# Two-layer graph transformer with mixture-of-experts and recurrent feed-forward layers

A Trainium2 kernel in raw Bass, and a series of changes to it. Each change is traced through the code, then its result is given.

The kernel keeps all node rows in `x_sb` and runs attention and feed-forward layers over them, with one instruction stream per engine and explicit semaphores between the streams. `recurrent_ffn` makes 30 iterations over 16 chunks of 8 tiles. In each slot the Tensor engine forms a product (in the first iteration a transpose) in `p_y`, the Scalar engine applies Tanh, the Vector engine mixes, the Scalar engine applies Silu into `g`, and a transpose into `p_gt` feeds the Vector engine's statistics. For each group of four chunks, `newton` builds `rstd` in small steps on the Vector engine, every step after the first waiting on the count in `s_nw`. `transpose_rstd` then places `rstd` in `p_rt`, the Scalar engine copies it to `rstd_row`, and GpSimd multiplies `g` by the spread rows in `rb` before the next iteration's product.

## The inputs

The reference program's inputs, by name, type and shape:

~~~text
x: float32 [128, 128, 128]
adj: int32 [128, 128, 128]
L0_gnn_Wq: float32 [128, 128]
L0_gnn_bq: float32 [128]
L0_gnn_Wk: float32 [128, 128]
L0_gnn_bk: float32 [128]
L0_gnn_Wv: float32 [128, 128]
L0_gnn_bv: float32 [128]
L0_gnn_Wo: float32 [128, 128]
L0_gnn_bo: float32 [128]
L0_gnn_gamma: float32 [128]
L0_gnn_beta: float32 [128]
L0_ffn_router_w: float32 [8, 128]
L0_ffn_w1: float32 [8, 128, 128]
L0_ffn_b1: float32 [8, 128]
L0_ffn_w2: float32 [8, 128, 128]
L0_ffn_b2: float32 [8, 128]
L1_gnn_Wq: float32 [128, 128]
L1_gnn_Wk: float32 [128, 128]
L1_gnn_Wv: float32 [128, 128]
L1_gnn_Wo: float32 [128, 128]
L1_gnn_bo: float32 [128]
L1_ffn_ln_w: float32 [128]
L1_ffn_ln_b: float32 [128]
L1_ffn_W: float32 [128, 128]
L1_ffn_b: float32 [128]
~~~

## The kernel

This version passes the check below. Parts that the changes do not touch are left out, as marked.

~~~python
import numpy as np
from contextlib import ExitStack
from concourse import bass, mybir
F32 = mybir.dt.float32
BF16 = mybir.dt.bfloat16
I32 = mybir.dt.int32
F32R = mybir.dt.float32r
ALU = mybir.AluOpType
ACT = mybir.ActivationFunctionType
AX = mybir.AxisListType
P = 128
EPS = 1e-5
MASKED = -2.0 ** 100
def graph_attention(nc, env, tag, x_sb, adj, weights, heads, transposed, normed, masked_op, mask_on_vector,
                    N_GRAPHS=128, x_in=None):
    D = P // heads
    HU = 4
    UG = heads // HU
    QG = 4
    NU = QG * UG
    QUADS = N_GRAPHS // QG
    TOTAL = QUADS * NU
    SCALE = float(np.float32(D) ** np.float32(-0.5))
    Q_SCALE, EXP_SCALE = (1.0, SCALE) if np.log2(SCALE) % 1 == 0 else (SCALE, 1.0)
    assert normed or Q_SCALE == 1.0
    VW = D + 1
    QUAD = QG * P
    FIRST_KEYS = 0 if UG == 1 else 1
    KEY_SLOTS = NU - 2 - FIRST_KEYS
    NORM_SLOTS = (NU // 2, NU // 2) if UG == 1 else (NU - 3, NU - 2)
    with ExitStack() as ctx:
        sb = lambda n, s, d=F32: ctx.enter_context(nc.sbuf_tensor(tag + n, s, d))
        pb = lambda n, s, d=F32: ctx.enter_context(nc.psum_tensor(tag + n, s, d))
        sem = lambda n: ctx.enter_context(nc.semaphore(tag + n))
# ... lines 35 to 118 left out
        def live(q, limit):
            return not isinstance(q, int) or 0 <= q < limit
        def wait(eng, s, value):
            if not isinstance(value, int) or value > 0:
                eng.wait_ge(s, value)
        def quads(eng, body):
            for j in (-1, 0, 1):
                body(j, 0)
                body(j, 1)
            with eng.Fori(2, QUADS // 2 - 1) as j:
                body(j, 0)
                body(j, 1)
            for j in (QUADS // 2 - 1, QUADS // 2):
                body(j, 0)
                body(j, 1)
# ... lines 134 to 136 left out
        def unit(k, u, ahead):
            return k + (u + ahead) // NU, (u + ahead) % NU
# ... lines 139 to 144 left out
        with nc.Block() as block:
# ... lines 146 to 170 left out
            def _(pool):
# ... lines 172 to 180 left out
                def body(j, par):
                    k = 2 * j + par
                    if live(k + 2, QUADS):
                        pool.wait_ge(s_var, k + 3)
                        nc.gpsimd.tensor_tensor(rstd[:], var[:], minus_half[:, 0:QG], ALU.pow).then_inc(s_rstd, 1)
                    if normed and live(k - 2, QUADS):
                        x_quad = x_sb[:, bass.ds((k - 2) * QG, QG), :]
                        pool.wait_ge(s_fn, k - 1)
                        nc.gpsimd.tensor_tensor(proj_n[:], proj_n[:], quad_row(gamma), ALU.mult).then_inc(s_fp, 1)
                        pool.wait_ge(s_fp, 2 * (k - 2) + 1)
                        nc.gpsimd.tensor_tensor(proj_n[:], proj_n[:], quad_row(beta), ALU.add).then_inc(s_fp, 1)
                        pool.wait_ge(s_fp, 2 * (k - 2) + 2)
                        nc.gpsimd.tensor_tensor(x_quad, x_quad, proj_n[:], ALU.add).then_inc(s_done, 1)
                    if live(k + 2, QUADS):
                        pool.wait_ge(s_adj[par], 16 * (j + 2))
                        wait(pool, mask_used, (k + 1) * NU)
                    if normed and live(k - 1, QUADS):
                        pool.wait_ge(s_fvar, k)
                        nc.gpsimd.tensor_tensor(rstd_o[:], var_o[:], minus_half[:, 0:QG], ALU.pow).then_inc(s_frstd, 1)
                    if not normed and live(k - 1, QUADS):
                        x_quad = x_sb[:, bass.ds((k - 1) * QG, QG), :]
                        pool.wait_ge(s_fin, k)
                        nc.gpsimd.tensor_tensor(x_quad, x_quad, quad_row(out_bias), ALU.add).then_inc(s_done, 1)
                    if live(k + 2, QUADS):
                        nc.gpsimd.tensor_scalar(mask[:, par], adj_in[:, par], 0.0, MASKED, masked_op,
# ... lines 206 to 209 left out
            def _(dve):
                chain = [0]
                def link(ins):
                    chain[0] += 1
                    ins.then_inc(s_prep, 1)
                    dve.wait_ge(s_prep, chain[0])
                dve.wait_ge(s_w, n_weights)
# ... lines 217 to 227 left out
                def stats_x(k):
                    if x_in is not None:
                        piece = [i for i in range(len(s_x)) if isinstance(k, int) and pieces[i] <= k < pieces[i + 1]]
                        dve.wait_ge(s_x[piece[0] if piece else -1], 16)
                    wait(dve, s_xn, k)
                    for g in range(0, QG, 2):
                        last = nc.vector.bn_stats(stats[:, g // 2].rearrange("p a s -> p (a s)"),
                                                  x_sb[:, bass.ds(k * QG + g, 2), :].rearrange("p a c -> p c a"))
                    last.then_inc(s_ln, 1)
                    dve.wait_ge(s_ln, k + 1)
                    nc.vector.tensor_scalar(var[:].rearrange("p (g a) -> p g a", a=2), stats[:, :, :, 2],
                                            1.0 / P, EPS, ALU.mult, ALU.add).then_inc(s_var, 1)
                def normalise_x(k, half):
                    dve.wait_ge(s_rstd, k + 1)
                    wait(dve, s_xt, k)
                    for g in range(half * QG // 2, (half + 1) * QG // 2):
                        last = nc.vector.tensor_scalar(xn[:, g, :], x_sb[:, k * QG + g, :], stats[:, g // 2, g % 2, 1:2],
                                                       rstd[:, g:g + 1], ALU.subtract, ALU.mult)
                    if half:
                        last.then_inc(s_xn, 1)
                def keys(k, par, some):
                    if some[0] == 0:
                        dve.wait_ge(s_kt, k + 1)
                        wait(dve, s_s, (k - 1) * NU)
                    for h in some:
                        last = nc.vector.tensor_scalar(k_heads[:, par, :, h, :], k_t[:].rearrange("p (g m) -> p g m", g=QG),
                                                       head_mask[:, h:h + 1], None, ALU.mult)
                    if some[-1] == heads - 1:
                        last.then_inc(s_k, 1)
                def add_mask(k, par, u):
                    n, b, g = k * NU + u, u % 2, u // UG
                    dve.wait_ge(s_s, n + 1)
                    if u == 0:
                        dve.wait_ge(s_mask, k + 1)
                    wait(dve, s_exp, n - 1)
                    nc.vector.tensor_tensor(masked[:, b], p_s[:, b], mask[:, par, g:g + 1, :].broadcast_to([P, HU, P]),
                                            ALU.add).then_inc(s_masked, 1)
                def maximum(k, u):
                    n, b = k * NU + u, u % 2
                    dve.wait_ge(s_masked if mask_on_vector else s_s, n + 1)
                    nc.vector.tensor_reduce(out=row_max[:, b], in_=scores_src[:, b], axis=AX.X,
                                            op=ALU.max).then_inc(s_max, 1)
                def scale_maximum(k, u):
                    n, b = k * NU + u, u % 2
                    dve.wait_ge(s_max, n + 1)
                    wait(dve, s_exp, n - 1)
                    nc.vector.tensor_scalar(neg_max[:, b], row_max[:, b], -EXP_SCALE, None, ALU.mult).then_inc(s_neg, 1)
                def invert_sums(k, u):
                    dve.wait_ge(s_pv, k * NU + u + 1)
                    nc.vector.reciprocal(rden[:], p_pv[:, :, D]).then_inc(s_rden, 1)
                def normalise(k, u):
                    h0 = (u % UG) * HU
                    dve.wait_ge(s_rden, k * NU + u + 1)
                    if u % UG == 0:
                        wait(dve, s_ct, k * QG + u // UG - 1)
                    dst = context[:, u // UG % 2, h0 * D:(h0 + HU) * D]
                    nc.vector.tensor_tensor(dst.rearrange("p (h c) -> p h c", h=HU), p_pv[:, :, 0:D],
                                            rden[:].rearrange("p (h a) -> p h a", a=1).broadcast_to([P, HU, D]),
                                            ALU.mult).then_inc(s_norm, 1)
                def take_projection(k):
                    dve.wait_ge(s_o, (k + 1) * QG)
                    if not normed:
                        x_quad = x_sb[:, bass.ds(k * QG, QG), :]
                        nc.vector.tensor_tensor(x_quad, x_quad, p_o[:], ALU.add).then_inc(s_fin, 1)
                        return
                    wait(dve, s_fn, k)
                    nc.vector.tensor_tensor(proj[:], p_o[:], quad_row(out_bias), ALU.add).then_inc(s_fin, 1)
                    dve.wait_ge(s_fin, k + 1)
                    for g in range(0, QG, 2):
# ... lines 297 to 300 left out
                    nc.vector.tensor_scalar(var_o[:].rearrange("p (g a) -> p g a", a=2), stats_o[:, :, :, 2],
                                            1.0 / P, EPS, ALU.mult, ALU.add).then_inc(s_fvar, 1)
                def normalise_projection(k):
                    dve.wait_ge(s_frstd, k + 1)
                    wait(dve, s_done, k)
                    for g in range(QG):
                        last = nc.vector.tensor_scalar(proj_n[:, g, :], proj[:, g, :], stats_o[:, g // 2, g % 2, 1:2],
                                                       rstd_o[:, g:g + 1], ALU.subtract, ALU.mult)
                    last.then_inc(s_fn, 1)
# ... lines 310 to 344 left out
            def _(pe):
# ... lines 346 to 366 left out
                def transpose_prob(n, b):
                    pe.wait_ge(s_exp, n + 1)
                    wait(pe, s_ptc, n)
                    for h in range(HU):
                        last = nc.tensor.transpose(p_pt[:, h, :], prob[:, b, h, :], ident[:])
                    last.then_inc(s_tr, 1)
# ... lines 373 to 382 left out
                def transpose_context(k, u):
                    graph = k * QG + u // UG
                    pe.wait_ge(s_norm, k * NU + u + 1)
                    wait(pe, s_ctc, graph)
                    nc.tensor.transpose(p_ct[:], context[:, u // UG % 2, :], ident[:]).then_inc(s_ct, 1)
                def project(k, u):
                    g = u // UG
                    pe.wait_ge(s_ctc, k * QG + g + 1)
                    if g == 0:
                        wait(pe, s_fin, k)
                    nc.tensor.matmul(p_o[:, g, :], context_t[:, g % 2, :], w_o[:], start=True, stop=True).then_inc(s_o, 1)
# ... lines 394 to 431 left out
                def exponentials(k, u):
                    n = k * NU + u
                    act.wait_ge(s_neg, n + 1)
                    wait(act, s_tr, n - 1)
                    for h in range(HU):
                        last = nc.scalar.activation(prob[:, u % 2, h, :], scores_src[:, u % 2, h, :], ACT.Exp,
                                                    bias=neg_max[:, u % 2, h:h + 1], scale=EXP_SCALE)
                    last.then_inc(s_exp, 1)
# ... lines 440 to 479 left out
def mixture_ffn(nc, env, x_sb, router_w, w1, b1, w2, b2, N_TILES=128):
    E = 8
    GT = 4
    GROUP = GT * P
    GROUPS = N_TILES // GT
    TOTAL = GROUPS * E
    GONE = -3.0e38
    with ExitStack() as ctx:
        sb = lambda n, s, d=F32: ctx.enter_context(nc.sbuf_tensor("m_" + n, s, d))
        pb = lambda n, s, d=F32: ctx.enter_context(nc.psum_tensor("m_" + n, s, d))
        sem = lambda n: ctx.enter_context(nc.semaphore("m_" + n))
# ... lines 491 to 559 left out
        def live(q, limit):
            return not isinstance(q, int) or 0 <= q < limit
        def wait(eng, s, value):
            if not isinstance(value, int) or value > 0:
                eng.wait_ge(s, value)
        def groups(eng, body):
            body(-2, 0)
            body(-1, 1)
            body(0, 0)
            body(1, 1)
            with eng.Fori(1, GROUPS // 2 - 1) as j:
                body(2 * j, 0)
                body(2 * j + 1, 1)
            body(GROUPS - 2, 0)
            body(GROUPS - 1, 1)
        per_tile = lambda t: t.rearrange("p (g a) -> p g a", a=1).broadcast_to([P, GT, E])
        p_rows = p_lg[:].rearrange("p g e -> p (g e)")[:, 0:2 * E]
        ROUTE = 11
        with nc.Block() as block:
            @block.sync
            def _(sp):
                sp.dma_start(rows_in[0:E, :], router_w).then_inc(s_w, 16)
                sp.dma_start(rows_in[E:2 * E, :], b1).then_inc(s_w, 16)
                sp.dma_start(w1_sb[:], w1.rearrange("e c f -> c e f")).then_inc(s_w, 16)
                sp.dma_start(w2_sb[:], w2.rearrange("e f d -> f e d")).then_inc(s_w, 16)
                sp.wait_ge(s_b2z, 1)
                for t in range(GT):
                    sp.dma_start(b2_blocks[t * E:(t + 1) * E, t, :], b2).then_inc(s_w, 16)
                sp.wait_ge(s_w, 16 * 8)
            @block.gpsimd
            def _(pool):
                nc.gpsimd.memset(b2_blocks[:], 0.0).then_inc(s_b2z, 1)
                nc.gpsimd.memset(euler[:], float(np.e)).then_inc(s_const, 1)
                nc.gpsimd.memset(ones[:], 1.0).then_inc(s_const, 1)
                nc.gpsimd.memset(minus_one[:], -1.0).then_inc(s_const, 1)
                for e in range(E):
                    nc.gpsimd.memset(index[:, :, e], float(e - E)).then_inc(s_const, 1)
                pool.wait_ge(s_const, E + 3)
                def body(k, par):
                    if live(k + 2, GROUPS):
                        pool.wait_ge(s_var, k + 3)
                        nc.gpsimd.tensor_tensor(rstd[:], var[:], minus_half[:, 0:GT], ALU.pow).then_inc(s_rstd, 1)
                    if live(k + 1, GROUPS):
                        g = k + 1
                        pool.wait_ge(s_gap, g + 1)
                        nc.gpsimd.tensor_tensor(ratio[:], euler[:], gap[:], ALU.pow).then_inc(s_share, 1)
                        pool.wait_ge(s_share, 6 * g + 1)
                        nc.gpsimd.tensor_tensor(total[:], ratio[:], ones[:], ALU.add).then_inc(s_share, 1)
                        pool.wait_ge(s_share, 6 * g + 2)
                        nc.gpsimd.tensor_tensor(share[:, 0], total[:], minus_one[:], ALU.pow).then_inc(s_share, 1)
# ... lines 610 to 617 left out
                        wait(pool, s_ct, g - 1)
                        nc.gpsimd.tensor_tensor(combine[:, 1 - par], weighted[:, 0], weighted[:, 1], ALU.add).then_inc(s_comb, 1)
                    if live(k + 2, GROUPS):
                        g = k + 2
                        x_group = x_sb[:, bass.ds(g * GT, GT), :]
                        pool.wait_ge(s_xn, g + 1)
                        nc.gpsimd.tensor_tensor(x_group, x_group, xn[:], ALU.add).then_inc(s_xadd, 1)
                groups(pool, body)
            @block.vector
            def _(dve):
# ... lines 628 to 668 left out
                def body(k, par):
                    for e in range(E):
                        n = k * E + e
                        if e == 0 and live(k + 2, GROUPS):
# ... lines 673 to 679 left out
                            nc.vector.tensor_scalar(var[:].rearrange("p (t a) -> p t a", a=2), stats[:, :, :, 2],
                                                    1.0 / P, EPS, ALU.mult, ALU.add).then_inc(s_var, 1)
                        if e >= 6 and live(k + 2, GROUPS):
                            g = k + 2
# ... lines 684 to 714 left out
                        if e == 5 and live(k, GROUPS):
                            dve.wait_ge(s_b2, k + 1)
                            dve.wait_ge(s_acc, n + 1)
                            x_group = x_sb[:, bass.ds(k * GT, GT), :]
                            nc.vector.tensor_tensor(x_group, x_group, p_b2[:], ALU.add).then_inc(s_b2a, 1)
                groups(dve, body)
            @block.tensor
            def _(pe):
                pe.wait_ge(s_w, 16 * 8)
                nc.tensor.transpose(p_rows, rows_in[:], ident[0:2 * E, 0:2 * E]).then_inc(s_rt, 1)
                pe.wait_ge(s_cols, 1)
                pe.wait_ge(s_w1, 2)
                def hidden_product(k, par, e):
                    n = k * E + e
                    if e == 0:
                        pe.wait_ge(s_lo, k + 1)
                    wait(pe, s_gelu, n - 1)
                    nc.tensor.matmul(p_h[:, e % 2, :], w1_lo[:, e, :], xt_hi[:, par, :], start=True, stop=False)
                    nc.tensor.matmul(p_h[:, e % 2, :], w1_hi[:, e, :], xt_lo[:, par, :], start=False, stop=False)
                    nc.tensor.matmul(p_h[:, e % 2, :], w1_hi[:, e, :], xt_hi[:, par, :],
                                     start=False, stop=True).then_inc(s_h, 1)
                def output_product(k, e):
                    n = k * E + e
                    pe.wait_ge(s_gelu, n + 1)
                    wait(pe, s_acc, n - 1)
                    for t in range(GT):
                        last = nc.tensor.matmul(p_y[:, e % 2, t, :], hidden[:, e % 2, t * P:(t + 1) * P],
                                                w2_sb[:, e, :], start=True, stop=True)
                    last.then_inc(s_y, 1)
                def body(k, par):
                    g = k + 1
                    for e in range(E):
# ... lines 747 to 753 left out
                        if e == 0 and live(g, GROUPS):
                            pe.wait_ge(s_xn, g + 1)
                            wait(pe, s_xtc, g)
                            for t in range(GT):
                                last = nc.tensor.transpose(p_xt[:, t * P:(t + 1) * P], xn[:, t, :], ident[:])
                            last.then_inc(s_xt, 1)
                        if e == 1 and live(g, GROUPS):
# ... lines 761 to 766 left out
                        if e == 1 and live(k, GROUPS):
                            pe.wait_ge(s_comb, k + 1)
                            wait(pe, s_ctc, k)
                            nc.tensor.transpose(p_ct[:], combine[:, par].rearrange("p g e -> p (g e)"),
                                                ident[:]).then_inc(s_ct, 1)
                        if e == 2 and live(k, GROUPS):
                            pe.wait_ge(s_ctc, k + 1)
# ... lines 774 to 777 left out
            def _(act):
                act.wait_ge(s_cols, 1)
                def gelu(k, e):
                    n = k * E + e
                    act.wait_ge(s_h, n + 1)
                    wait(act, s_y, n - 1)
                    nc.scalar.activation(hidden[:, e % 2, :], p_h[:, e % 2, :], ACT.Gelu,
                                         bias=cols[:, 1, e:e + 1]).then_inc(s_gelu, 1)
                def body(k, par):
                    g = k + 1
                    for e in range(E):
                        if e < E - 1:
                            if live(k, GROUPS):
                                gelu(k, e + 1)
                        elif live(g, GROUPS):
                            gelu(g, 0)
                        if e == 0 and live(g, GROUPS):
                            act.wait_ge(s_xt, g + 1)
                            wait(act, s_h, (g - 1) * E)
                            wait(act, s_lg, g - 1)
                            wait(act, s_lo, g - 1)
                            nc.scalar.copy(xt_hi[:, 1 - par, :], p_xt[:])
                            nc.scalar.copy(xn_t[:, 1 - par, :], p_xt[:]).then_inc(s_xtc, 1)
                        if e == 1 and live(g, GROUPS):
                            act.wait_ge(s_lg, g + 1)
                            wait(act, s_comb, g)
                            nc.scalar.copy(logits[:], p_lg[:]).then_inc(s_lgc, 1)
                        if e == 1 and live(k, GROUPS):
                            act.wait_ge(s_ct, k + 1)
                            wait(act, s_b2, k)
                            nc.scalar.copy(combine_t[:], p_ct[:]).then_inc(s_ctc, 1)
                groups(act, body)
def recurrent_ffn(nc, env, x_sb, out_dram, ln_w, ln_b, w_dram, b_dram, N_TILES=128, ITERS=30):
    CT, UT, UNITS = 8, 4, 2
    CHUNK, UNIT = CT * P, UT * P
    CHUNKS = N_TILES // CT
    GC = 4
    GROUPS = CHUNKS // GC
    GTILES = GC * CT
    SLOTS = ITERS * CHUNKS
    ALL_GROUPS = ITERS * GROUPS
    CHAIN, XCHAIN = 11, 12
    MAGIC = 1597463007.0
    OUTS = 4
    with ExitStack() as ctx:
        sb = lambda n, s, d=F32: ctx.enter_context(nc.sbuf_tensor("d_" + n, s, d))
        pb = lambda n, s, d=F32: ctx.enter_context(nc.psum_tensor("d_" + n, s, d))
        sem = lambda n: ctx.enter_context(nc.semaphore("d_" + n))
        ident = env["ident"]
        row_dram = nc.dram_tensor("d_rstd_rows", [2, GTILES, P], F32).ap()
        w_rows = sb("w_rows", [P, P])
        w_centred = sb("w_centred", [P, P])
        w_main = sb("w_main", [P, P])
        lnw_bc = sb("lnw_bc", [P, P])
        lnb_bc = sb("lnb_bc", [P, P])
        bias_rep = sb("bias_rep", [P, P])
        bias_bc = sb("bias_bc", [P, P])
        row_sum = sb("row_sum", [P, 1])
        bias = sb("bias", [P, 1])
        b_col = sb("b_col", [P, 1])
        th = sb("th", [P, 2, CHUNK])
        g = sb("g", [P, CHUNKS, CHUNK])
        rb = sb("rb", [P, 2 * GC, CHUNK])
        stats = sb("stats", [P, 2, GTILES // 2, 2, 3])
        rstd = sb("rstd", [P, GTILES])
        rstd_row = sb("rstd_row", [GTILES, 2, P])
        stats_x = sb("stats_x", [P, GROUPS, GTILES // 2, 2, 3])
        rstd_x = sb("rstd_x", [P, GROUPS, GTILES])
        shift_x = sb("shift_x", [P, GROUPS, GTILES])
        out_sb = sb("out_sb", [P, OUTS, UNIT])
        p_y = pb("p_y", [P, 2, CHUNK])
        p_gt = pb("p_gt", [P, CHUNK])
        p_row = pb("p_row", [P, UNIT])
        p_nw = pb("p_nw", [P, UNIT])
        p_rt = p_row[0:GTILES, 0:P]
        v, work, v_x, work_x = (p_nw[:, n * GTILES:(n + 1) * GTILES] for n in range(4))
        s_load = sem("weights_loaded")
        s_prep = sem("prep_chain")
        s_prep_pe = sem("prep_transposed")
        s_xst = sem("x_stats_ready")
        s_xnw = sem("x_newton_chain")
        s_xn = sem("xn_ready")
        s_y = sem("product_ready")
        s_th = sem("tanh_ready")
        s_u = sem("u_ready")
        s_g = sem("g_ready")
        s_gt = sem("g_transposed")
        s_bn = sem("stats_ready")
        s_nw = sem("newton_chain")
        s_rt = sem("rstd_transposed")
        s_row = sem("row_ready")
        s_dw = [sem(f"row_stored_{n}") for n in range(2)]
        s_rb = [sem(f"row_spread_{n}") for n in range(2 * GC)]
        s_gs = sem("g_scaled")
        s_xb = sem("x_biased")
        s_sum = sem("result_summed")
        s_out = [sem(f"result_stored_{n}") for n in range(OUTS)]
        cols = lambda u: slice(u * UNIT, (u + 1) * UNIT)
        out_v = out_dram.rearrange("g n c -> n g c")
        def units(s, u):
            return s * UNITS + u + 1
        def wait(eng, s, value):
            if not isinstance(value, int) or value > 0:
                eng.wait_ge(s, value)
        def live(s):
            return not isinstance(s, int) or 0 <= s < SLOTS
        def live_group(k):
            return not isinstance(k, int) or 0 <= k < ALL_GROUPS
        def iterations(eng, body):
            body(0)
            body(1)
            with eng.Fori(2, ITERS) as i:
                body(i)
            body(ITERS)
        first = lambda i: isinstance(i, int) and i == 0
        last = lambda i: isinstance(i, int) and i == ITERS
        with nc.Block() as block:
# ... lines 895 to 921 left out
            def _(pool):
                def scale(i, c):
                    q, j = c // GC, c % GC
                    buf = (q % 2) * GC + j
                    pool.wait_ge(s_rb[buf], 16 * ((GROUPS // 2) * (i - 1) + q // 2 + 1))
                    nc.gpsimd.tensor_tensor(g[:, c, :], g[:, c, :], rb[:, buf, :], ALU.mult).then_inc(s_gs, 1)
                with pool.Fori(1, CHUNKS + 1) as i:
# ... lines 929 to 933 left out
                    nc.gpsimd.tensor_tensor(x_chunk, x_chunk,
                                            bias_bc[:].rearrange("p (a c) -> p a c", a=1).broadcast_to([P, CT, P]),
                                            ALU.add).then_inc(s_xb, 1)
                with pool.Fori(CHUNKS + 1, ITERS + 1) as i:
                    for c in range(CHUNKS):
                        scale(i, c)
            @block.vector
            def _(dve):
                chain = [0]
                def link(ins):
                    chain[0] += 1
                    ins.then_inc(s_prep, 1)
                    dve.wait_ge(s_prep, chain[0])
                def stats_of_x(c):
                    q, j = c // GC, c % GC
                    for t in range(0, CT, 2):
                        ins = nc.vector.bn_stats(stats_x[:, q, (j * CT + t) // 2].rearrange("p a s -> p (a s)"),
                                                 x_sb[:, c * CT + t:c * CT + t + 2, :].rearrange("p a c -> p c a"))
                    ins.then_inc(s_xst, 1)
                def newton_of_x(q, n):
                    y = rstd_x[:, q, :]
                    if n == 0:
                        dve.wait_ge(s_xst, (q + 1) * GC)
                        ins = nc.vector.tensor_scalar(v_x.rearrange("p (t a) -> p t a", a=2), stats_x[:, q, :, :, 2],
                                                      1.0 / P, EPS, ALU.mult, ALU.add)
                    else:
                        dve.wait_ge(s_xnw, q * XCHAIN + n)
                        if n == 1:
                            ins = nc.vector.tensor_scalar(y.bitcast(I32), v_x.bitcast(I32), -0.5, MAGIC, ALU.mult, ALU.add)
                        elif n == XCHAIN - 1:
                            ins = nc.vector.scalar_tensor_tensor(
                                out=shift_x[:, q, :].rearrange("p (t a) -> p t a", a=2), in0=stats_x[:, q, :, :, 1],
                                scalar=-1.0, in1=y.rearrange("p (t a) -> p t a", a=2), op0=ALU.mult, op1=ALU.mult)
                        elif n % 3 == 2:
                            ins = nc.vector.tensor_tensor(work_x, v_x, y, ALU.mult)
                        elif n % 3 == 0:
                            ins = nc.vector.scalar_tensor_tensor(out=work_x, in0=work_x, scalar=-0.5, in1=y,
                                                                 op0=ALU.mult, op1=ALU.mult)
                        else:
                            ins = nc.vector.scalar_tensor_tensor(out=y, in0=work_x, scalar=1.5, in1=y,
                                                                 op0=ALU.add, op1=ALU.mult)
                    ins.then_inc(s_xnw, 1)
                def mix(s, b, u):
                    dve.wait_ge(s_th, units(s, u))
                    nc.vector.scalar_tensor_tensor(out=th[:, b, cols(u)], in0=th[:, b, cols(u)], scalar=0.01,
                                                   in1=p_y[:, b, cols(u)], op0=ALU.mult, op1=ALU.add).then_inc(s_u, 1)
                def statistics(s, c, u):
                    q, j = c // GC, c % GC
                    dve.wait_ge(s_gt, units(s, u))
                    for t in range(u * UT, (u + 1) * UT, 2):
                        ins = nc.vector.bn_stats(stats[:, q % 2, (j * CT + t) // 2].rearrange("p a s -> p (a s)"),
                                                 p_gt[:, t * P:(t + 2) * P].rearrange("p (a c) -> p c a", a=2))
                    ins.then_inc(s_bn, 1)
                def newton(k, q, n):
                    if n == 0:
                        dve.wait_ge(s_bn, units(GC * k + GC - 1, UNITS - 1))
                        ins = nc.vector.tensor_scalar(v.rearrange("p (t a) -> p t a", a=2), stats[:, q % 2, :, :, 2],
                                                      P * EPS, None, ALU.add)
                    else:
                        dve.wait_ge(s_nw, CHAIN * k + n)
                        if n == 1:
                            wait(dve, s_rt, k)
                            ins = nc.vector.tensor_scalar(rstd[:].bitcast(I32), v.bitcast(I32), -0.5, MAGIC,
                                                          ALU.mult, ALU.add)
                        elif n % 3 == 2:
                            ins = nc.vector.tensor_tensor(work, v, rstd[:], ALU.mult)
                        elif n % 3 == 0:
                            ins = nc.vector.scalar_tensor_tensor(out=work, in0=work, scalar=-0.5, in1=rstd[:],
                                                                 op0=ALU.mult, op1=ALU.mult)
                        else:
                            ins = nc.vector.scalar_tensor_tensor(out=rstd[:], in0=work, scalar=1.5, in1=rstd[:],
                                                                 op0=ALU.add, op1=ALU.mult)
                    ins.then_inc(s_nw, 1)
                def newton_part(i, c, place):
                    k, q = GROUPS * i + (c - 6) // GC, (c - 6) // GC % GROUPS
                    for n in range(4 * ((c - 6) % GC) + 2 * place, 4 * ((c - 6) % GC) + 2 * place + 2):
                        if n < CHAIN and live_group(k):
                            newton(k, q, n)
                def add_x(o, u):
                    n = o * UNITS + u
                    dve.wait_ge(s_y, units(SLOTS + o, u))
                    wait(dve, s_out[n % OUTS], 16 * (n // OUTS))
                    tile = o * CT + u * UT
                    nc.vector.tensor_tensor(out_sb[:, n % OUTS].rearrange("p (t c) -> p t c", t=UT),
                                            p_y[:, o % 2, cols(u)].rearrange("p (t c) -> p t c", t=UT),
                                            x_sb[:, tile:tile + UT, :], ALU.add).then_inc(s_sum, 1)
                def body(i):
                    for c in range(CHUNKS):
                        s = CHUNKS * i + c
                        if live(s - 1):
                            mix(s - 1, (c - 1) % 2, 1)
                        elif last(i):
                            add_x(c - 1, 1)
                        if live(s - 2):
                            statistics(s - 2, (c - 2) % CHUNKS, 0)
                        newton_part(i, c, 0)
                        if live(s):
                            mix(s, c % 2, 0)
                        else:
                            add_x(c, 0)
                        if live(s - 2):
                            statistics(s - 2, (c - 2) % CHUNKS, 1)
                        newton_part(i, c, 1)
                        if first(i):
                            if c in (0, 1, 4, 5, 8, 9):
                                for n in range(c % GC * 6, c % GC * 6 + 6):
                                    newton_of_x(1 + c // GC, n)
                            if c + 2 * GC < CHUNKS:
                                stats_of_x(c + 2 * GC)
                for c in range(GC):
                    stats_of_x(c)
                for c in range(GC):
                    stats_of_x(GC + c)
                    for n in range(3 * c, 3 * c + 3):
                        newton_of_x(0, n)
                dve.wait_ge(s_load, 64)
                link(nc.vector.tensor_tensor(w_centred[:], w_rows[:], lnw_bc[:], ALU.mult))
                link(nc.vector.tensor_reduce(out=row_sum[:], in_=w_centred[:], axis=AX.X, op=ALU.add))
                link(nc.vector.tensor_scalar(row_sum[:], row_sum[:], 1.0 / P, None, ALU.mult))
                link(nc.vector.tensor_scalar(w_centred[:], w_centred[:], row_sum[:], float(np.sqrt(P)),
                                             ALU.subtract, ALU.mult))
                link(nc.vector.tensor_tensor(lnb_bc[:], w_rows[:], lnb_bc[:], ALU.mult))
                link(nc.vector.tensor_reduce(out=bias[:], in_=lnb_bc[:], axis=AX.X, op=ALU.add))
                link(nc.vector.tensor_tensor(bias[:], bias[:], b_col[:], ALU.add))
                link(nc.vector.tensor_copy(bias_rep[:], bias[:].broadcast_to([P, P])))
                dve.wait_ge(s_prep_pe, 2)
                link(nc.vector.tensor_copy(w_main[:], p_gt[:, 0:P]))
                link(nc.vector.tensor_copy(bias_bc[:], p_gt[:, P:2 * P]))
                iterations(dve, body)
                dve.wait_ge(s_xb, CHUNKS)
                add_x(CHUNKS - 1, 1)
            @block.tensor
            def _(pe):
                pe.wait_ge(s_prep, 4)
                nc.tensor.transpose(p_gt[:, 0:P], w_centred[:], ident[:]).then_inc(s_prep_pe, 1)
                pe.wait_ge(s_prep, 8)
                nc.tensor.transpose(p_gt[:, P:2 * P], bias_rep[:], ident[:]).then_inc(s_prep_pe, 1)
                pe.wait_ge(s_prep, 10)
                def bank_taken(s, u):
                    if isinstance(s, int) and s - 2 >= SLOTS:
                        pe.wait_ge(s_sum, units(s - 2 - SLOTS, u))
                    else:
                        wait(pe, s_u, units(s - 2, u))
                def transpose_x(c, u):
                    pe.wait_ge(s_xn, units(c, u))
                    for t in range(u * UT, (u + 1) * UT):
                        ins = nc.tensor.transpose(p_y[:, c % 2, t * P:(t + 1) * P], g[:, c, t * P:(t + 1) * P], ident[:])
                    ins.then_inc(s_y, 1)
                def product(s, c, u):
                    pe.wait_ge(s_gs, s - CHUNKS + 1)
                    nc.tensor.matmul(p_y[:, c % 2, cols(u)], w_main[:], g[:, c, cols(u)],
                                     start=True, stop=True).then_inc(s_y, 1)
                def last_product(s, c, u):
                    pe.wait_ge(s_gs, s - CHUNKS + 1)
                    for t in range(u * UT, (u + 1) * UT):
                        ins = nc.tensor.matmul(p_y[:, c % 2, t * P:(t + 1) * P], g[:, c, t * P:(t + 1) * P], w_main[:],
                                               start=True, stop=True)
                    ins.then_inc(s_y, 1)
                def transpose_g(s, c, u):
                    pe.wait_ge(s_g, units(s, u))
                    wait(pe, s_bn, units(s - 1, u))
                    for t in range(u * UT, (u + 1) * UT):
                        ins = nc.tensor.transpose(p_gt[:, t * P:(t + 1) * P], g[:, c, t * P:(t + 1) * P], ident[:])
                    ins.then_inc(s_gt, 1)
                def transpose_rstd(k):
                    pe.wait_ge(s_nw, CHAIN * (k + 1))
                    wait(pe, s_row, k)
                    nc.tensor.transpose(p_rt, rstd[:], ident[:]).then_inc(s_rt, 1)
                def body(i):
                    for c in range(CHUNKS):
                        s = CHUNKS * i + c
                        for u in range(UNITS):
                            bank_taken(s, u)
                            if first(i):
                                transpose_x(c, u)
                            elif last(i):
                                last_product(s, c, u)
                            else:
                                product(s, c, u)
                            if live(s - 2):
                                transpose_g(s - 2, (c - 2) % CHUNKS, u)
                        k = GROUPS * i + (c - 9) // GC
                        if c % GC == 1 and live_group(k):
                            transpose_rstd(k)
                iterations(pe, body)
            @block.scalar
            def _(act):
                def normalise_x(c, u):
                    q = c // GC
                    act.wait_ge(s_xnw, (q + 1) * XCHAIN)
                    for t in range(u * UT, (u + 1) * UT):
                        n = c % GC * CT + t
                        ins = nc.scalar.activation(g[:, c, t * P:(t + 1) * P], x_sb[:, c * CT + t, :], ACT.Identity,
                                                   bias=shift_x[:, q, n:n + 1], scale=rstd_x[:, q, n:n + 1])
                    ins.then_inc(s_xn, 1)
                def tanh(s, b, u, col):
                    act.wait_ge(s_y, units(s, u))
                    wait(act, s_g, units(s - 2, u))
                    nc.scalar.activation(th[:, b, cols(u)], p_y[:, b, cols(u)], ACT.Tanh, bias=col).then_inc(s_th, 1)
                def silu(s, c, u, col):
                    act.wait_ge(s_u, units(s, u))
                    nc.scalar.activation(g[:, c, cols(u)], th[:, c % 2, cols(u)], ACT.Silu, bias=col).then_inc(s_g, 1)
                def store(o, u):
                    n = o * UNITS + u
                    act.wait_ge(s_sum, n + 1)
                    tile = o * CT + u * UT
                    act.dma_start(out_v[:, tile:tile + UT, :],
                                  out_sb[:, n % OUTS].rearrange("p (t c) -> p t c", t=UT)).then_inc(s_out[n % OUTS], 16)
                def body(i):
                    col = 0.0 if first(i) else bias[:]
                    for c in range(CHUNKS):
# ... lines 1145 to 1150 left out
                        if c % GC == 2 and live_group(k):
                            use = (GROUPS // 2) * (i + (c - 10) // GC // GROUPS) + q // 2
                            act.wait_ge(s_rt, k + 1)
                            wait(act, s_dw[q % 2], 16 * use)
                            nc.scalar.copy(rstd_row[:, q % 2, :], p_rt).then_inc(s_row, 1)
                        if live(s):
                            tanh(s, c % 2, 1, col)
# ... lines 1158 to 1172 left out
def make_constants(nc, ident, ident_bf, minus_half):
    with nc.semaphore("constants") as s_const, nc.Block() as block:
        @block.gpsimd
        def _(pool):
            nc.gpsimd.memset(ident[:], 0.0).then_inc(s_const, 1)
            nc.gpsimd.memset(ident_bf[:], 0.0).then_inc(s_const, 1)
            nc.gpsimd.memset(minus_half[:], -0.5).then_inc(s_const, 1)
            pool.wait_ge(s_const, 3)
            for m in (ident, ident_bf):
                nc.gpsimd.affine_select(out=m[:], in_=m[:], compare_op=ALU.not_equal, fill=1.0, base=0,
                                        pattern=[[-1, P]], channel_multiplier=1).then_inc(s_const, 1)
            pool.wait_ge(s_const, 5)
def graph_transformer(nc, arg, out):
    n_graphs = arg["x"].shape[0]
    with ExitStack() as ctx:
        x_sb = ctx.enter_context(nc.sbuf_tensor("x_sb", [P, n_graphs, P], F32))
        ident = ctx.enter_context(nc.sbuf_tensor("ident", [P, P], F32))
        ident_bf = ctx.enter_context(nc.sbuf_tensor("ident_bf", [P, P], BF16))
        minus_half = ctx.enter_context(nc.sbuf_tensor("minus_half", [P, P], F32))
# ... lines 1192 to 1196 left out
        mixture_ffn(nc, env, x_sb, *[arg["L0_ffn_" + name] for name in ("router_w", "w1", "b1", "w2", "b2")],
                    N_TILES=n_graphs)
# ... lines 1199 to 1201 left out
        recurrent_ffn(nc, env, x_sb, out, *[arg["L1_ffn_" + name] for name in ("ln_w", "ln_b", "W", "b")],
                      N_TILES=n_graphs)
_INS = ["x", "adj", "L0_gnn_Wq", "L0_gnn_bq", "L0_gnn_Wk", "L0_gnn_bk", "L0_gnn_Wv", "L0_gnn_bv", "L0_gnn_Wo",
# ... lines 1205 to 1207 left out
def kernel(**inputs):
# ... lines 1209 to 1212 left out
    for name in _INS:
        a = np.ascontiguousarray(inputs[name])
        arrays[f"in_{name}_dram"] = a
        arg[name] = nc.dram_tensor(f"in_{name}_dram", a.shape, mybir.dt.from_np(a.dtype), kind="ExternalInput").ap()
    out = nc.dram_tensor("out_0_dram", inputs["x"].shape, F32, kind="ExternalOutput").ap()
# ... lines 1218 to 1221 left out
~~~

## The check

Each version is built for the chip and then run in the instruction-level simulator with its race detector on. The run must end, and the outputs must be finite and agree with the reference within bounds. A version can fail by a data race (a PSUM bank conflict among them), a semaphore race, a deadlock, NaN or inf, wrong values, a read of memory that it has not written, or a refusal by the build. The simulator fills memory that was never written with NaN and refuses most reads of bytes that still belong to an earlier tile.

## Change 1, to the kernel above

~~~diff
--- before.py
+++ after.py
@@ -816,8 +816,9 @@
     GTILES = GC * CT
     SLOTS = ITERS * CHUNKS
     ALL_GROUPS = ITERS * GROUPS
-    CHAIN, XCHAIN = 11, 12
+    CHAIN, XCHAIN, PLACES = 10, 12, 3
     MAGIC = 1597463007.0
+    RSTD_SCALE = 3.0 / 8.0
     OUTS = 4
     with ExitStack() as ctx:
         sb = lambda n, s, d=F32: ctx.enter_context(nc.sbuf_tensor("d_" + n, s, d))
@@ -840,6 +841,7 @@
         rb = sb("rb", [P, 2 * GC, CHUNK])
         stats = sb("stats", [P, 2, GTILES // 2, 2, 3])
         rstd = sb("rstd", [P, GTILES])
+        vy2 = sb("vy2", [P, GTILES])
         rstd_row = sb("rstd_row", [GTILES, 2, P])
         stats_x = sb("stats_x", [P, GROUPS, GTILES // 2, 2, 3])
         rstd_x = sb("rstd_x", [P, GROUPS, GTILES])
@@ -985,6 +987,7 @@
                                                  p_gt[:, t * P:(t + 2) * P].rearrange("p (a c) -> p c a", a=2))
                     ins.then_inc(s_bn, 1)
                 def newton(k, q, n):
+                    y = rstd[:]
                     if n == 0:
                         dve.wait_ge(s_bn, units(GC * k + GC - 1, UNITS - 1))
                         ins = nc.vector.tensor_scalar(v.rearrange("p (t a) -> p t a", a=2), stats[:, q % 2, :, :, 2],
@@ -1006,9 +1009,9 @@
                     ins.then_inc(s_nw, 1)
                 def newton_part(i, c, place):
                     k, q = GROUPS * i + (c - 6) // GC, (c - 6) // GC % GROUPS
-                    for n in range(4 * ((c - 6) % GC) + 2 * place, 4 * ((c - 6) % GC) + 2 * place + 2):
-                        if n < CHAIN and live_group(k):
-                            newton(k, q, n)
+                    n = PLACES * ((c - 6) % GC) + place
+                    if n < CHAIN and live_group(k):
+                        newton(k, q, n)
                 def add_x(o, u):
                     n = o * UNITS + u
                     dve.wait_ge(s_y, units(SLOTS + o, u))
@@ -1024,16 +1027,17 @@
                             mix(s - 1, (c - 1) % 2, 1)
                         elif last(i):
                             add_x(c - 1, 1)
+                        newton_part(i, c, 0)
                         if live(s - 2):
                             statistics(s - 2, (c - 2) % CHUNKS, 0)
-                        newton_part(i, c, 0)
+                        newton_part(i, c, 1)
                         if live(s):
                             mix(s, c % 2, 0)
                         else:
                             add_x(c, 0)
                         if live(s - 2):
                             statistics(s - 2, (c - 2) % CHUNKS, 1)
-                        newton_part(i, c, 1)
+                        newton_part(i, c, 2)
                         if first(i):
                             if c in (0, 1, 4, 5, 8, 9):
                                 for n in range(c % GC * 6, c % GC * 6 + 6):
@@ -1050,7 +1054,7 @@
                 link(nc.vector.tensor_tensor(w_centred[:], w_rows[:], lnw_bc[:], ALU.mult))
                 link(nc.vector.tensor_reduce(out=row_sum[:], in_=w_centred[:], axis=AX.X, op=ALU.add))
                 link(nc.vector.tensor_scalar(row_sum[:], row_sum[:], 1.0 / P, None, ALU.mult))
-                link(nc.vector.tensor_scalar(w_centred[:], w_centred[:], row_sum[:], float(np.sqrt(P)),
+                link(nc.vector.tensor_scalar(w_centred[:], w_centred[:], row_sum[:], RSTD_SCALE * float(np.sqrt(P)),
                                              ALU.subtract, ALU.mult))
                 link(nc.vector.tensor_tensor(lnb_bc[:], w_rows[:], lnb_bc[:], ALU.mult))
                 link(nc.vector.tensor_reduce(out=bias[:], in_=lnb_bc[:], axis=AX.X, op=ALU.add))
~~~

The change sets `CHAIN` to 10, has `newton_part` issue one step at each of three places, allocates `vy2`, and multiplies the `w_centred` factor by `RSTD_SCALE`. Two things are to be checked: whether the steps of `newton` leave `rstd` with a factor that cancels `RSTD_SCALE` in `w_main`, and whether the new places issue every step before `transpose_rstd` needs `s_nw` at `CHAIN * (k + 1)`.

Step 0 sets `v` to the sum of squared deviations plus `P * EPS`, which is 128·(var + EPS). Steps 2 to 4 and steps 5 to 7 each map y to y·(1.5 - 0.5·v·y²), whose fixed point is v^-0.5. With `CHAIN` at 10, steps 8 and 9 write only `work`. `rstd` therefore ends at v^-0.5 with factor 1, and the sqrt(128) in `w_centred` alone cancels the 128 in `v`. `w_centred`, and its transpose `w_main`, now also carry `RSTD_SCALE`, 0.375. Nothing in the chain supplies 8/3, so `product` and `last_product` deliver 0.375 of the intended result.

`n = PLACES * ((c - 6) % GC) + place` gives 0, 1, 2 at c = 6, then 3, 4, 5, then 6, 7, 8, and 9 at place 0 of c = 9. That is ten increments, each step once, and `transpose_rstd(k)` in chunk 9 waits for 10(k + 1). The order holds.

The run ends, but `bias` is unscaled while the weights shrink, so every iteration from the second on computes different activations and the output is wrong.

Verdict: it gives wrong values.

Result: the version gave wrong values.

~~~text
output 0 (128, 128, 128): relative error 1.936e-01 (under 2e-2 is asked for); farthest at (91, 72, 45): -2.9826176166534424 for -0.22440624237060547
~~~

## Change 2, to the kernel above

~~~diff
--- before.py
+++ after.py
@@ -816,8 +816,9 @@
     GTILES = GC * CT
     SLOTS = ITERS * CHUNKS
     ALL_GROUPS = ITERS * GROUPS
-    CHAIN, XCHAIN = 11, 12
+    CHAIN, XCHAIN, PLACES = 10, 12, 3
     MAGIC = 1597463007.0
+    RSTD_SCALE = 3.0 / 8.0
     OUTS = 4
     with ExitStack() as ctx:
         sb = lambda n, s, d=F32: ctx.enter_context(nc.sbuf_tensor("d_" + n, s, d))
~~~

The change lowers `CHAIN` from 11 to 10 and defines the constants `PLACES` and `RSTD_SCALE`, which no other line uses yet. Two things are to be checked: whether `rstd` is accurate enough after the `newton` steps with `n` below 10, and whether every wait on `s_nw`, in `newton` and in `transpose_rstd`, matches ten increments per group.

Step 1 seeds `rstd` through `MAGIC`, which leaves a relative error of at most about 3.5e-2. Steps 2 to 4 are one Newton pass and steps 5 to 7 a second. Each pass turns an error e into about 1.5·e², so the error falls to 1.8e-3 and then to about 5e-6. Step 8 and step 9 write only `work`. `rstd` is thus final at step 7, correct to a few parts per million with factor 1, and `w_centred` keeps its plain sqrt(P).

`newton_part` issues 0 to 3 at c = 6, 4 to 7 at c = 7, and 8, 9 at c = 8; 10 and 11 fail `n < CHAIN`. Each group adds ten to `s_nw`, so `CHAIN * k + n` counts every step before step n, and `transpose_rstd(k)` at 10(k + 1) runs after step 9.

Step 0 of the next group overwrites `v` without an `s_nw` wait. The last reader of `v` is step 8, and step 9's wait at 10k + 9 has already seen it complete. Step 1 of that group waits on `s_rt` for k + 1 transposes before rewriting `rstd`.

Verdict: it passes the check.

Result: the version passed the check.

## Change 3, to the kernel above

~~~diff
--- before.py
+++ after.py
@@ -847,10 +847,9 @@
         out_sb = sb("out_sb", [P, OUTS, UNIT])
         p_y = pb("p_y", [P, 2, CHUNK])
         p_gt = pb("p_gt", [P, CHUNK])
-        p_row = pb("p_row", [P, UNIT])
-        p_nw = pb("p_nw", [P, UNIT])
-        p_rt = p_row[0:GTILES, 0:P]
-        v, work, v_x, work_x = (p_nw[:, n * GTILES:(n + 1) * GTILES] for n in range(4))
+        p_small = pb("p_small", [P, P + 4 * GTILES])
+        p_rt = p_small[0:GTILES, 0:P]
+        v, work, v_x, work_x = (p_small[:, P + n * GTILES:P + (n + 1) * GTILES] for n in range(4))
         s_load = sem("weights_loaded")
         s_prep = sem("prep_chain")
         s_prep_pe = sem("prep_transposed")
~~~

The change replaces the PSUM tensors `p_row` and `p_nw` by one tensor `p_small`, from which `p_rt`, `v`, `work`, `v_x` and `work_x` are sliced. Two things are to be checked: whether the five slices occupy disjoint columns within `p_small`, and whether the semaphores keep Vector accesses to that bank apart from the transpose into `p_rt` and the Scalar engine's copy from it.

`p_small` has 128 + 4·32 = 256 columns. `p_rt` takes columns 0 to 127 on partitions 0 to 31; `v`, `work`, `v_x` and `work_x` take 32 columns each from 128, 160, 192 and 224. No bytes overlap. The tensor is 1 KiB per partition, so all five slices lie in one 2 KiB bank, and all of them use partitions 0 to 31.

In trip 0 the Vector engine issues step 10 of group 0 at place 1 of c = 8, and after it, in the same chunk, `newton_of_x(3, n)` for n = 0 to 5, which write `v_x` and `work_x`. At c = 9 the Tensor engine's `transpose_rstd(0)` waits for `s_nw` at 11, which step 10 supplies. Its other waits in that chunk, on `s_u`, `s_xn`, `s_g` and `s_bn`, concern no Vector work issued after step 10. Nothing orders the write of `work_x` at n = 5 before the transpose into `p_rt`.

The PSUM page of the Trainium skill makes two engines in one bank and quadrant at once a hardware collision, even on disjoint columns. Step 0 of group 1, at c = 10, waits only on `s_bn`, and in the printed lines nothing orders it after the Scalar engine's copy from `p_rt`; that exposure comes later.

Verdict: it fails with a data race.

Result: the version failed with a data race.

~~~text
PsumBankConflict: PSUM bank conflict (core 0): PE WRITE(d_p_small) and the earlier DVE WRITE(d_p_small) both use PSUM bank 6, partitions 0-31, and nothing orders them: the earlier instruction is DVE instruction #4794 and engine PE is only synchronized with DVE instructions through #4788. Two engines may not access one 2048-byte PSUM bank within the same 32-partition quadrant at the same time, reads included and whether or not their bytes overlap (here partitions 0-127 on DVE and 0-31 on PE): the bank is one single-ported RAM per partition and the hardware does not arbitrate. On trn2 the NEFF runs to completion and NRT reports TRAINIUM_NC_ERROR_TYPE_PSUM_COLLISION (NRT_EXEC_COMPLETED_WITH_ERR, code 1004), a colliding read can return corrupted data and a colliding Activation or DVE write is mostly dropped; measured for every pairing of a PE write, an Activation read or write and a DVE read or write in one block, clean across quadrants and across banks. Order the two with a semaphore wait, or put them on different banks. (neuron-cc's scheduler fences such pairs, in a pass concourse does not run; Tile serializes the accesses to each PSUM bank.)
[cut]
~~~

## Change 4, on top of change 2

~~~diff
--- before.py
+++ after.py
@@ -841,6 +841,7 @@
         rb = sb("rb", [P, 2 * GC, CHUNK])
         stats = sb("stats", [P, 2, GTILES // 2, 2, 3])
         rstd = sb("rstd", [P, GTILES])
+        vy2 = sb("vy2", [P, GTILES])
         rstd_row = sb("rstd_row", [GTILES, 2, P])
         stats_x = sb("stats_x", [P, GROUPS, GTILES // 2, 2, 3])
         rstd_x = sb("rstd_x", [P, GROUPS, GTILES])
@@ -986,6 +987,7 @@
                                                  p_gt[:, t * P:(t + 2) * P].rearrange("p (a c) -> p c a", a=2))
                     ins.then_inc(s_bn, 1)
                 def newton(k, q, n):
+                    y = rstd[:]
                     if n == 0:
                         dve.wait_ge(s_bn, units(GC * k + GC - 1, UNITS - 1))
                         ins = nc.vector.tensor_scalar(v.rearrange("p (t a) -> p t a", a=2), stats[:, q % 2, :, :, 2],
@@ -994,22 +996,28 @@
                         dve.wait_ge(s_nw, CHAIN * k + n)
                         if n == 1:
                             wait(dve, s_rt, k)
-                            ins = nc.vector.tensor_scalar(rstd[:].bitcast(I32), v.bitcast(I32), -0.5, MAGIC,
-                                                          ALU.mult, ALU.add)
-                        elif n % 3 == 2:
-                            ins = nc.vector.tensor_tensor(work, v, rstd[:], ALU.mult)
-                        elif n % 3 == 0:
-                            ins = nc.vector.scalar_tensor_tensor(out=work, in0=work, scalar=-0.5, in1=rstd[:],
+                            ins = nc.vector.tensor_scalar(y.bitcast(I32), v.bitcast(I32), -0.5, MAGIC, ALU.mult, ALU.add)
+                        elif n == 2 or n == 7:
+                            ins = nc.vector.tensor_tensor(work, v, y, ALU.mult)
+                        elif n == 3:
+                            ins = nc.vector.tensor_tensor(vy2[:], work, y, ALU.mult)
+                        elif n == 4:
+                            ins = nc.vector.scalar_tensor_tensor(out=work, in0=vy2[:], scalar=-10.0 / 3.0, in1=work,
+                                                                 op0=ALU.add, op1=ALU.mult)
+                        elif n == 5:
+                            ins = nc.vector.tensor_tensor(work, work, y, ALU.mult)
+                        elif n == 8:
+                            ins = nc.vector.scalar_tensor_tensor(out=work, in0=work, scalar=-0.5 * RSTD_SCALE ** 2, in1=y,
                                                                  op0=ALU.mult, op1=ALU.mult)
                         else:
-                            ins = nc.vector.scalar_tensor_tensor(out=rstd[:], in0=work, scalar=1.5, in1=rstd[:],
+                            ins = nc.vector.scalar_tensor_tensor(out=y, in0=work, scalar=5.0 if n == 6 else 1.5, in1=y,
                                                                  op0=ALU.add, op1=ALU.mult)
                     ins.then_inc(s_nw, 1)
                 def newton_part(i, c, place):
                     k, q = GROUPS * i + (c - 6) // GC, (c - 6) // GC % GROUPS
-                    for n in range(4 * ((c - 6) % GC) + 2 * place, 4 * ((c - 6) % GC) + 2 * place + 2):
-                        if n < CHAIN and live_group(k):
-                            newton(k, q, n)
+                    n = PLACES * ((c - 6) % GC) + place
+                    if n < CHAIN and live_group(k):
+                        newton(k, q, n)
                 def add_x(o, u):
                     n = o * UNITS + u
                     dve.wait_ge(s_y, units(SLOTS + o, u))
@@ -1025,16 +1033,17 @@
                             mix(s - 1, (c - 1) % 2, 1)
                         elif last(i):
                             add_x(c - 1, 1)
+                        newton_part(i, c, 0)
                         if live(s - 2):
                             statistics(s - 2, (c - 2) % CHUNKS, 0)
-                        newton_part(i, c, 0)
+                        newton_part(i, c, 1)
                         if live(s):
                             mix(s, c % 2, 0)
                         else:
                             add_x(c, 0)
                         if live(s - 2):
                             statistics(s - 2, (c - 2) % CHUNKS, 1)
-                        newton_part(i, c, 1)
+                        newton_part(i, c, 2)
                         if first(i):
                             if c in (0, 1, 4, 5, 8, 9):
                                 for n in range(c % GC * 6, c % GC * 6 + 6):
~~~

The change gives `newton` a ten-step chain that uses `vy2` and `RSTD_SCALE`, and has `newton_part` issue one step at each of three places per chunk. Two things are to be checked: whether the factor that the chain leaves in `rstd` agrees with the factor in `w_centred`, and whether the three places issue steps 0 to 9 once each, in order, before `transpose_rstd` needs them.

Write t for v·y². Steps 2 and 3 put v·y in `work` and t in `vy2`. Step 4 makes `work` (t - 10/3)·v·y, step 5 makes it t² - 10t/3, and step 6 sets y to y·(t² - 10t/3 + 5). At t = 1 that bracket is 8/3, so y becomes (8/3)·v^-0.5. Steps 7 to 9 apply y·(1.5 - 0.5·(3/8)²·v·y²), whose fixed point is again (8/3)·v^-0.5. `rstd` ends with factor 8/3. The `w_centred` line still multiplies by `float(np.sqrt(P))` alone, which cancels only the 128 in `v`. `g` times `w_main` is therefore 8/3 of its proper size in every `product` and `last_product`.

`newton_part` gives 0, 1, 2 at c = 6, 3, 4, 5 at c = 7, 6, 7, 8 at c = 8, and 9 at place 0 of c = 9. Each step runs once, steps 1 to 9 behind their waits at 10k + n, and `transpose_rstd(k)` waits for 10(k + 1). No step is lost or unordered.

The run completes with the recurrent term 2.67 times its proper size against an unscaled `bias` and `x_sb`, so the output values are wrong.

Verdict: it gives wrong values.

Result: the version gave wrong values.

~~~text
output 0 (128, 128, 128): relative error 6.370e-01 (under 2e-2 is asked for); farthest at (85, 21, 94): 12.1104097366333 for 3.0951414108276367
~~~

## Change 5, on top of change 2

~~~diff
--- before.py
+++ after.py
@@ -841,6 +841,7 @@
         rb = sb("rb", [P, 2 * GC, CHUNK])
         stats = sb("stats", [P, 2, GTILES // 2, 2, 3])
         rstd = sb("rstd", [P, GTILES])
+        vy2 = sb("vy2", [P, GTILES])
         rstd_row = sb("rstd_row", [GTILES, 2, P])
         stats_x = sb("stats_x", [P, GROUPS, GTILES // 2, 2, 3])
         rstd_x = sb("rstd_x", [P, GROUPS, GTILES])
@@ -1025,16 +1026,17 @@
                             mix(s - 1, (c - 1) % 2, 1)
                         elif last(i):
                             add_x(c - 1, 1)
+                        newton_part(i, c, 0)
                         if live(s - 2):
                             statistics(s - 2, (c - 2) % CHUNKS, 0)
-                        newton_part(i, c, 0)
+                        newton_part(i, c, 1)
                         if live(s):
                             mix(s, c % 2, 0)
                         else:
                             add_x(c, 0)
                         if live(s - 2):
                             statistics(s - 2, (c - 2) % CHUNKS, 1)
-                        newton_part(i, c, 1)
+                        newton_part(i, c, 2)
                         if first(i):
                             if c in (0, 1, 4, 5, 8, 9):
                                 for n in range(c % GC * 6, c % GC * 6 + 6):
~~~

The change allocates `vy2` and has the Vector `body` call `newton_part` at three places per chunk, 0, 1 and 2, leaving `newton_part` itself as it was. Two things are to be checked: whether the step ranges that `newton_part` derives from the three places cover each `n` below `CHAIN` once per group, and whether step 0's wait on `s_bn` is met at its earlier position.

`newton_part` still takes two steps per place from a base of four per chunk: `range(4 * ((c - 6) % GC) + 2 * place, 4 * ((c - 6) % GC) + 2 * place + 2)`. Three places make six steps. At c = 6 they are 0 to 5, at c = 7 they are 4 to 9, and at c = 8 they are 8 and 9. Steps 4, 5, 8 and 9 run twice, 14 increments against a `CHAIN` of 10.

In group 0 the first step 5 writes `work` from `v` and `rstd` and raises `s_nw` to 6. The next chain step, at place 0 of c = 7, is step 4 again. It reads `work` but waits only for `s_nw` at 4, which the first step 3 supplied. `stats_of_x(14)` and `mix` stand between and wait for neither step 5 nor anything after it. The Trainium skill's Vector page says that the flush between Vector instructions does not make a same-engine read-after-write safe and that AWS's compiler treats one as needing a semaphore, so the detector counts this read as a race. Its value is wrong too: `work` then holds v·rstd.

Step 0's wait at 8k + 8 on `s_bn` is met by `statistics` issued up to the chunk before it, c = 5 for group 0, so that position holds.

Verdict: it fails with a data race.

Result: the version failed with a data race.

~~~text
RaceCondition: Single-core race (core 0)
READ(d_p_nw) without proper synchronization with prior op WRITE(d_p_nw) which is DVE instruction #4763, but this READ is only synchronized with DVE instructions through #4762.
Prior Instruction I-8365 : DVE TensorTensor wait:S[d_newton_chain]>=5 out=[dt.float32@d_p_nw_set+32:[[512, 128], [1, 32]]] in=[dt.float32@d_p_nw_set:[[512, 128], [1, 32]], dt.float32@d_rstd_set:[[32, 128], [1, 32]]] op=AluOpType.mult  update:S[d_newton_chain]++1
[cut]
~~~
